# A change to a kernel

A Trainium2 kernel in raw Bass. Each change is traced through the code before it is run; then its result is given, and at the end why.

## The inputs

From the reference program:

~~~python
kernel_name = 'mk_gnn_preln_d2_gnn_r16_5cc7c0'
~~~

The reference program's inputs, by name, type and shape:

~~~text
x: float32 [3125, 768]
src: int32 [50000]
dst: int32 [50000]
L0_gnn_W1: float32 [768, 768]
L0_gnn_b1: float32 [768]
L0_gnn_W2: float32 [768, 768]
L0_gnn_b2: float32 [768]
L1_gnn_W_fc: float32 [64, 64]
L1_gnn_attn_l: float32 [12, 64]
L1_gnn_attn_r: float32 [12, 64]
L1_gnn_W_res: float32 [64, 64]
~~~

## The kernel

This version passes the check below. Parts that the changes do not touch are left out, as marked.

~~~python
from contextlib import ExitStack
import concourse.bass as bass
from concourse import mybir
F32 = mybir.dt.float32
BF16 = mybir.dt.bfloat16
I32 = mybir.dt.int32
ALU = mybir.AluOpType
ACT = mybir.ActivationFunctionType
ds = bass.ds
P = 128
N = 3125
D = 768
E = 50000
H = 12
DH = D // H
NT = -(-N // P)
LAST = N - (NT - 1) * P
KB = D // P
# ... lines 19 to 30 left out
UD = 32
US = P // UD
# ... lines 33 to 40 left out
QB = 6
QCAP = 120
# ... lines 43 to 45 left out
GB = D // US
# ... lines 47 to 59 left out
def gnn_kernel(nc, x, src, dst, w1t, b1, w2t, b2, wfc, wfct, attn_lt, attn_rt, wrest, out):
    ctx = ExitStack()
    def sb(stack, name, shape, dt=F32):
        return stack.enter_context(nc.sbuf_tensor(name, shape, dt))
    def pb(stack, name, cols=512, dt=F32):
        return stack.enter_context(nc.psum_tensor(name, [P, cols], dt))
    def sem(stack, name):
        return stack.enter_context(nc.semaphore(name))
# ... lines 68 to 74 left out
    with ctx:
# ... lines 76 to 85 left out
        ident = sb(ctx, "ident", [P, P])
# ... lines 87 to 89 left out
        passed = sem(ctx, "passed")
# ... lines 91 to 97 left out
        with ExitStack() as st:
# ... lines 99 to 201 left out
            with nc.Block() as block:
# ... lines 203 to 228 left out
                def _(eng):
# ... lines 230 to 235 left out
                    eng.memset(ident[:, :], 0.0).then_inc(s_pool, 1)
# ... lines 237 to 248 left out
                    eng.iota(iota0[:, :], pattern=[[1, UD]], base=0, channel_multiplier=0, allow_small_or_imprecise_dtypes=True).then_inc(u_const, 1)
# ... lines 250 to 255 left out
                    eng.affine_select(out=cum[:, :], in_=cum[:, :], compare_op=ALU.is_gt, fill=0.0, base=0,
                                      pattern=[[UD, US + 1]], channel_multiplier=-1).then_inc(u_fixed, 1)
# ... lines 258 to 274 left out
                def _(eng):
# ... lines 276 to 283 left out
                    eng.scalar_tensor_tensor(out=pack_f[:, :], in0=pack_d[:, :], scalar=float(1 << SHIFT), in1=pack_s[:, :], op0=ALU.mult, op1=ALU.add).then_inc(u_packed, 1)
                    with eng.Fori(0, HCOLS // HSTEP // 2) as i:
                        for par in range(2):
                            eng.wait_ge(s_hdone, i * 2 + par + 1)
                            for hot_, n, value in ((lo_hot, PH, lo), (hi_hot, 2 * NT, hi)):
                                eng.tensor_tensor(hot_[:, par, :, :], iota0b[:, 0:n].unsqueeze(1).to_broadcast([P, HSTEP, n]),
                                                  value[:, ds((i * 2 + par) * HSTEP, HSTEP)].unsqueeze(2).to_broadcast([P, HSTEP, n]), ALU.is_equal).then_inc(s_lo, 1)
                    for j in range(NT):
                        if j % XG == 0:
                            eng.wait_ge(s_x[j // XG], 32 if j == NT - XG else 16)
                        for h in range(2):
                            last = eng.bn_stats(stats[:, j, h, :], nodes[:, j, h * D // 2:(h + 1) * D // 2])
# ... lines 296 to 299 left out
                    eng.tensor_scalar(std[:, :], mv[:, :, 1], EPS, None, ALU.add).then_inc(s_var, 1)
                    eng.wait_ge(s_hdone, 3 + HCOLS // HSTEP)
                    link(eng.tensor_copy(counts[:, :], ps_h[:, 0:NT]))
                    eng.tensor_scalar(dinv[:, :], counts[:, :], 1.0, None, ALU.add).then_inc(s_var, 1)
# ... lines 304 to 307 left out
                    link(eng.tensor_tensor(sc[:, :], std[:, :], dinv[:, :], ALU.mult))
                    link(eng.scalar_tensor_tensor(out=bi[:, :], in0=mv[:, :, 0], scalar=-1.0, in1=sc[:, :], op0=ALU.mult, op1=ALU.mult))
# ... lines 310 to 317 left out
                    link(eng.tensor_reduce(tq[:, 1:2], over[:, :], mybir.AxisListType.X, ALU.add))
                    link(eng.tensor_scalar(over_m[:, :], n_of[:, :], float(MAIN), 0.0, ALU.subtract, ALU.max))
                    link(eng.tensor_reduce(fits[:, 1:2], over_m[:, :], mybir.AxisListType.X, ALU.add))
                    link(eng.tensor_scalar(fits[:, 0:1], fits[:, 1:2], float(P), None, ALU.is_le))
                    link(eng.tensor_scalar(fits[:, 1:2], fits[:, 0:1], -1.0, 1.0, ALU.mult, ALU.add))
                    link(eng.tensor_scalar(tq[:, 1:2], tq[:, 1:2], -1.0, 0.0, ALU.add, ALU.max))
                    link(eng.tensor_scalar(tq[:, 1:2], tq[:, 1:2], fits[:, 1:2], 1.0, ALU.mult, ALU.add))
                    eng.sem_inc(u_step, 1)
                    link(eng.tensor_scalar(share[:, :], over_m[:, :], float(-PART), fits[:, 0:1], ALU.add, ALU.mult))
                    link(eng.tensor_scalar(share[:, :], share[:, :], float(PART), None, ALU.add))
                    link(eng.memset(share0[:, 0:1], 0.0))
                    for s in range(1, US):
                        link(eng.tensor_tensor(share0[:, s:s + 1], share0[:, s - 1:s], share[:, s - 1:s], ALU.add))
                    eng.wait_ge(u_pe, 2)
                    link(eng.tensor_copy(base[:, :], ps_c[0:NT, 8:10]))
                    link(eng.tensor_tensor(qend[:, :], base[:, 1:2], tq[:, 1:2], ALU.add))
                    link(eng.tensor_scalar(past[:, :], quad_no[:, :], qend[:, 0:1], None, ALU.is_lt))
                    link(eng.scalar_tensor_tensor(out=owner[:, :], in0=quad_no[:, :], scalar=base[:, 1:2], in1=past[:, :], op0=ALU.is_ge, op1=ALU.mult))
                    link(eng.tensor_scalar(tq[:, 0:1], base[:, 1:2], float(CAP), None, ALU.mult))
                    link(eng.tensor_scalar(first_e[:, :], upto[:, 0:US], base[:, 0:1], tq[:, 0:1], ALU.add, ALU.subtract))
                    link(eng.tensor_scalar(rest_e[:, :], n_of[:, :], tq[:, 0:1], None, ALU.add))
                    link(eng.tensor_tensor(first_x[:, :], first_e[:, :], share0[:, :], ALU.subtract))
                    of_quad = owner[:, :].unsqueeze(2).to_broadcast([NT, QCAP, US])
                    eng.tensor_tensor(own_first[:, :, :, 0:CPU], owner[:, :].unsqueeze(2).unsqueeze(3).to_broadcast([NT, QCAP, US, CPU]),
                                      first_e[:, :].unsqueeze(1).unsqueeze(3).to_broadcast([NT, QCAP, US, CPU]), ALU.mult)
                    eng.tensor_tensor(own_first[:, :, :, CPU], of_quad, first_x[:, :].unsqueeze(1).to_broadcast([NT, QCAP, US]), ALU.mult)
                    eng.tensor_tensor(own_a[:, :, :, CPU], of_quad, share0[:, :].unsqueeze(1).to_broadcast([NT, QCAP, US]), ALU.mult)
                    link(eng.tensor_tensor(own_rest[:, :, :], rest_e[:, :].unsqueeze(1).to_broadcast([NT, QCAP, US]),
                                           steps[0:NT, :].unsqueeze(2).to_broadcast([NT, QCAP, US]), ALU.subtract))
                    link(eng.tensor_tensor(own_rest[:, :, :], own_rest[:, :, :], of_quad, ALU.mult))
                    link(eng.tensor_scalar(own_b[:, :, :, CPU], own_rest[:, :, :], float(MAIN), 0.0, ALU.subtract, ALU.max))
                    link(eng.tensor_tensor(own_b[:, :, :, CPU], own_b[:, :, :, CPU], share[:, :].unsqueeze(1).to_broadcast([NT, QCAP, US]), ALU.min))
                    link(eng.tensor_tensor(own_b[:, :, :, CPU], own_b[:, :, :, CPU], own_a[:, :, :, CPU], ALU.add))
# ... lines 351 to 354 left out
                    link(eng.tensor_scalar(pairs_i[:, 1:2], qptr[:, NT:NT + 1], float(2 * QB - 1), float(-(-(1 << 16) // (2 * QB))), ALU.add, ALU.mult))
                    link(eng.tensor_single_scalar(pairs_i[:, 0:1], pairs_i[:, 1:2], 16, ALU.arith_shift_right))
                    link(eng.tensor_tensor(row_e[:, :], ps_c[0:UR, 128:128 + QCAP // QB], steps[0:UR, 0::QB], ALU.add))
# ... lines 358 to 365 left out
                    with eng.Fori(0, pairs) as i:
                        for k in range(2):
# ... lines 368 to 373 left out
                            eng.tensor_tensor(out_u[:, :, :, 0:CPU], posn[:, :, 0:CPU].unsqueeze(1).to_broadcast([P, QB, US, CPU]),
                                              left[:, ds(q0, QB), :].unsqueeze(3).to_broadcast([P, QB, US, CPU]), ALU.is_ge)
                            place = posn[:, :, CPU].unsqueeze(1).to_broadcast([P, QB, US])
# ... lines 377 to 382 left out
                            eng.tensor_scalar(dst_u[:, :, :, :], both_i[:, :, :, :], SHIFT, UD - 1, ALU.arith_shift_right, ALU.bitwise_and)
                            eng.tensor_tensor(out_u[:, :, :, CPU], out_u[:, :, :, CPU], past_x[:, :, :], ALU.add)
                            eng.tensor_single_scalar(row_d[:, :], row_d[:, :], SHIFT, ALU.arith_shift_right).then_inc(u_dec, 1)
                            eng.wait_ge(u_dec, n0 + 2)
                            eng.scalar_tensor_tensor(out=src_x[:, :, :], in0=out_u[:, :, :, CPU], scalar=1.0, in1=src_u[:, :, :], op0=ALU.is_lt, op1=ALU.mult)
                            eng.scalar_tensor_tensor(out=units[:, ds(q0, QB), QC:TABLE].bitcast(BF16), in0=out_u[:, :, :, :].rearrange("p q s c -> p q (s c)"), scalar=-float(P),
                                                     in1=dst_u[:, :, :, :].rearrange("p q s c -> p q (s c)"), op0=ALU.mult, op1=ALU.add)
                            eng.tensor_tensor(same_f[:, :], row_d[:, 1:P + 1], row_d[:, 0:P], ALU.not_equal).then_inc(u_dec, 1)
                            eng.wait_ge(u_dec, n0 + 3)
                            eng.tensor_tensor(src_h[:, :, :], src_x[:, :, 0:2], src_x[:, :, 2:4], ALU.add)
                            eng.scalar_tensor_tensor(out=same_f[:, :], in0=row_no[:, :], scalar=ab[:, 0, ds(i * 2 + k, 1)], in1=same_f[:, :], op0=ALU.is_ge, op1=ALU.mult).then_inc(u_dec, 1)
                            eng.wait_ge(u_dec, n0 + 4)
                            eng.tensor_tensor(units[:, ds(q0, QB), QX:QC], src_h[:, :, 0:1], src_h[:, :, 1:2], ALU.add)
                            eng.scalar_tensor_tensor(out=same_f[:, :], in0=row_no[:, :], scalar=ab[:, 1, ds(i * 2 + k, 1)], in1=same_f[:, :], op0=ALU.is_lt, op1=ALU.mult).then_inc(u_dec, 1)
                            eng.wait_ge(u_dec, n0 + 5)
                            eng.tensor_scalar(same[:, ds(i * 2 + k, 1), :].rearrange("p a e -> p (a e)"), same_f[:, :], -BIG, None, ALU.mult).then_inc(u_dec, 1)
# ... lines 399 to 401 left out
                def _(eng):
# ... lines 403 to 406 left out
                    with eng.Fori(0, HCOLS // HSTEP // 2) as i:
                        for par in range(2):
                            eng.wait_ge(s_lo, (i * 2 + par) * 2 + 2)
                            for k in range(HSTEP):
                                for u in range(2):
                                    last = eng.matmul(ps_h[u * PH:(u + 1) * PH, 0:NT], lo_hot[:, par, k, :], hi_hot[:, par, k, :].rearrange("p (t u) -> p t u", u=2)[:, :, u],
                                                      start=False, stop=True, skip_group_check=True)
                            last.then_inc(s_hdone, 1)
                    eng.matmul(ps_h[:, 0:NT], zeros_b[:, :], zeros_b[:, 0:NT], start=False, stop=True,
                               skip_group_check=True).then_inc(s_hdone, 1)
# ... lines 417 to 422 left out
                    eng.transpose(ps_c[0:1, 64:64 + NT], base[:, 1:2], ident[0:NT, 0:NT])
                    eng.transpose(ps_c[0:1, 96:96 + NT], qend[:, :], ident[0:NT, 0:NT])
                    eng.matmul(ps_c[0:UR, 128:128 + QCAP // QB], offs[:, :, :, :].rearrange("p q s c -> p (q s c)"), ones[0:NT, 0:QCAP // QB], start=True, stop=False, skip_group_check=True)
                    for b in range(QCAP // QB):
                        last = eng.matmul(ps_c[0:UR, 128 + b:129 + b], own_first[:, b * QB:(b + 1) * QB, :, :].rearrange("p q s c -> p (q s c)"),
                                          ones[0:NT, 0:1], start=False, stop=True, skip_group_check=True)
# ... lines 429 to 432 left out
                    for n, of_row in enumerate((own_a, own_b)):
                        for b in range(QCAP // QB):
                            c0 = 32 + n * (QCAP // QB) + b
                            last = eng.matmul(ps_h[0:UR, c0:c0 + 1], of_row[:, b * QB:(b + 1) * QB, :, :].rearrange("p q s c -> p (q s c)"), ones[0:NT, 0:1],
                                              start=True, stop=True, skip_group_check=True)
# ... lines 438 to 440 left out
                    with eng.Fori(0, pairs) as i:
                        for k in range(2):
                            eng.wait_ge(u_rows[k], i * 16 + 16)
                            eng.transpose(ps_cols[k][:, 0:UR], rows[:, k, 1:P + 1], ident[0:UR, 0:UR]).then_inc(u_cols[k], 1)
# ... lines 445 to 474 left out
        ring = sb(by_conv, "ring_c", [P, QC, D])
        hots = [sb(by_conv, f"hots{k}", [P, n, UD]) for k, n in enumerate((2 * CPU, 2 * CPU, US))]
        slot = [sb(by_conv, f"slot_c{t}", [P, QH + t], I32) for t in range(2)]
        weights = [sb(by_conv, f"weights{k}", [P, KB, D]) for k in range(2)]
        biases = [sb(by_conv, f"biases{k}", [P, D]) for k in range(2)]
        zero2 = sb(by_conv, "zero2", [P, 2])
        s_w = [sem(by_conv, f"s_w{k}") for k in range(2)]
        def convolution(tag, table, layer, first):
            with ExitStack() as st:
                w, bias_b = weights[layer], biases[layer]
                sum_t = sb(st, f"sum_t{tag}", [P, KB, P])
# ... lines 486 to 504 left out
                def block_of(par, s, g):
                    c0 = (s // 2) * 512 + (s % 2) * GB
                    return ps_sum[par][g * UD:(g + 1) * UD, c0:c0 + GB]
                with nc.Block() as block:
                    @block.gpsimd
                    def _(eng):
                        def fetch(q, nu):
# ... lines 512 to 514 left out
                            for t in range(2):
                                eng.wait_ge(slot_ready[t], q + 1)
                                eng.sem_inc(passed, 1)
                                for s in range(2 * t, min(2 * t + 2, nu)):
                                    eng.wait_ge(unit_done[s], q + 1)
                                    eng.sem_inc(passed, 1)
# ... lines 521 to 523 left out
                            eng.sem_inc(passed, 1)
# ... lines 525 to 532 left out
                    def _(eng):
                        if first:
                            for k, (wt, bias) in enumerate(((w1t, b1), (w2t, b2))):
                                for g in range(US):
                                    eng.dma_start(weights[k][g * UD:(g + 1) * UD, :, :], wt[g * GB:(g + 1) * GB, :].rearrange("(b i) n -> i b n", i=UD)).then_inc(s_w[k], 16)
                                eng.dma_start(biases[k][:, :], bias.rearrange("(a n) -> a n", a=1).to_broadcast([P, D])).then_inc(s_w[k], 16)
# ... lines 539 to 581 left out
                    def _(eng):
# ... lines 583 to 585 left out
                        def add(par, s, hot, rows, start=False):
                            for g in range(US):
                                last = eng.matmul(block_of(par, s, g), hot, rows[:, g * GB:(g + 1) * GB], start=start, stop=True, skip_group_check=True)
                            return last
                        def step(j, par):
                            if has(j, 0):
# ... lines 592 to 595 left out
                                for b in range(2):
                                    eng.matmul(ps_sum[par][:, b * 512:b * 512 + 2], ident[:, :], zero2[:, :], start=True, stop=True, skip_group_check=True)
                                def visit(q):
                                    for s in range(units_of(j)):
                                        eng.wait_ge(hot_ready[s // 2], q + 1)
                                        eng.wait_ge(rows_in[s], q * (16 * CPU) + 16 * CPU)
                                        for c in range(CPU):
                                            last = add(par, s, hots[s // 2][:, (s % 2) * CPU + c, :], ring[:, s * CPU + c, :])
# ... lines 604 to 606 left out
                                    for s in range(units_of(j)):
                                        last = add(par, s, hots[2][:, s, :], ring[:, QX, :])
                                    last.then_inc(extra_done, 1)
                                quads_of(eng, j, visit)
                            if has(j, 1):
# ... lines 612 to 615 left out
                                for c0, n in HALVES:
                                    for k in range(KB):
                                        last = eng.matmul(ps_y[:, c0:c0 + n], sum_t[:, k, :], w[:, k, c0:c0 + n], start=(k == 0), stop=(k == KB - 1))
# ... lines 619 to 621 left out
                    def _(eng):
                        eng.memset(zero2[:, :], 0.0).then_inc(s_b, 1)
                        def next_hot(k, q):
                            dl = units[:, ds(q, 1), QC:TABLE].bitcast(BF16).rearrange("p a (s c) -> p (a s) c", c=UC)
                            if k < 2:
                                of = dl[:, 2 * k:2 * k + 2, 0:CPU].unsqueeze(3).to_broadcast([P, 2, CPU, UD])
                                eng.tensor_tensor(hots[k][:, :, :].rearrange("p (s c) d -> p s c d", c=CPU), iota0[:, :].unsqueeze(1).unsqueeze(2).to_broadcast([P, 2, CPU, UD]),
                                                  of, ALU.is_equal).then_inc(hot_ready[k], 1)
                            else:
                                eng.tensor_tensor(hots[2][:, :, :], iota0[:, :].unsqueeze(1).to_broadcast([P, US, UD]),
                                                  dl[:, :, CPU].unsqueeze(2).to_broadcast([P, US, UD]), ALU.is_equal).then_inc(hot_ready[2], 1)
                        def step(j, par):
                            if has(j, 0):
# ... lines 635 to 641 left out
                                for s in range(US):
                                    for g in range(US):
                                        block_ = block_of(par, s, g)
                                        last = eng.tensor_tensor(block_, block_, nodes[s * UD:(s + 1) * UD, ds(j, 1), g * GB:(g + 1) * GB].rearrange("p a d -> p (a d)"), ALU.add)
# ... lines 646 to 649 left out
                                for b in range(2):
                                    last = eng.transpose(sum_t[:, :, b * 2 * UD:(b + 1) * 2 * UD].rearrange("p k (s d) -> p s k d", d=UD),
                                                         ps_sum[par][:, b * 512:b * 512 + 2 * GB].rearrange("p (s k d) -> p s k d", s=2, d=UD))
                                last.then_inc(s_tr, 1)
                            if has(j, 1):
# ... lines 655 to 657 left out
                                if first:
                                    eng.scalar_tensor_tensor(out=node(jj), in0=ps_y[:, 0:D], scalar=dinv[:, ds(jj, 1)], in1=bias_b[:, :], op0=ALU.mult, op1=ALU.add).then_inc(s_b, 1)
                                else:
                                    eng.wait_ge(s_xl, jj * 16 + 16)
                                    eng.scalar_tensor_tensor(out=node(jj), in0=ps_y[:, 0:D], scalar=dinv[:, ds(jj, 1)], in1=node(jj), op0=ALU.mult, op1=ALU.add).then_inc(s_b, 1)
                                    eng.wait_ge(s_b, jj + 2)
                                    eng.tensor_tensor(node(jj), node(jj), bias_b[:, :], ALU.add).then_inc(s_o, 1)
                                    eng.wait_ge(s_o, jj + 1)
                                    for h in range(2):
                                        eng.bn_stats(stats2[:, ds(jj, 1), h, :].rearrange("p a s -> p (a s)"),
                                                     nodes[:, ds(jj, 1), h * D // 2:(h + 1) * D // 2].rearrange("p a d -> p (a d)"))
# ... lines 669 to 675 left out
        with ExitStack() as st:
# ... lines 677 to 679 left out
            wfc2 = sb(st, "wfc2", [DH, 2, DH])
            attn_t = sb(st, "attn_t", [DH, 2 * H])
            maps = sb(st, "maps", [P, KB, P + 4])
            blk = sb(st, "blk", [P, 2, DH])
            h2 = sb(st, "h2", [P, 2, D])
            h2_t = sb(st, "h2_t", [P, 2, D])
# ... lines 686 to 704 left out
            HK = KB // 2
# ... lines 706 to 709 left out
            with nc.Block() as block:
                @block.sync
                def _(eng):
# ... lines 713 to 717 left out
                    for q, w in ((0, wfct),):
                        eng.dma_start(blk[0:DH, q, :], w).then_inc(s_blk, 16)
                        eng.dma_start(blk[DH:P, q + 1, :], w).then_inc(s_blk, 16)
# ... lines 721 to 736 left out
                def _(eng):
                    link = chained(eng, s_dve)
                    eng.memset(maps[:, :, P:P + 4], 0.0)
                    for par in range(2):
                        eng.memset(heads_of(par)[:, :, DH], 1.0)
# ... lines 742 to 746 left out
                    eng.tensor_scalar(std[:, :], mv[:, :, 1], EPS, None, ALU.add).then_inc(s_var, 1)
                    eng.wait_ge(s_fold, 1)
                    for half, which in ((0, 0), (1, 1)):
                        rows = slice(half * DH, half * DH + DH)
# ... lines 751 to 755 left out
                    link(eng.tensor_copy(maps[:, :, 0:P], blk[:, :, :].rearrange("p a c -> p (a c)").unsqueeze(1).to_broadcast([P, KB, P])))
                    eng.wait_ge(s_sqrt, 1)
                    link(eng.reciprocal(std[:, :], std[:, :]))
                    link(eng.scalar_tensor_tensor(out=bi[:, :], in0=mv[:, :, 0], scalar=-1.0, in1=std[:, :], op0=ALU.mult, op1=ALU.mult))
                    eng.sem_inc(s_ready, 1)
                    def transposed(j, par, stored):
# ... lines 762 to 764 left out
                        eng.tensor_copy(h2_t[:, par, :], ps_t[:, 0:D]).then_inc(s_tc, 1)
                    def rest(j, par, half, stored):
# ... lines 767 to 770 left out
                        heads = slice(half * 2 * HK, (half + 1) * 2 * HK)
                        eng.tensor_copy(ft[:, par, H * FH + half * 2 * HK:H * FH + (half + 1) * 2 * HK].rearrange("p (k t) -> p k t", t=2), terms[:, :, 0:2])
                        eng.tensor_copy(a2[:, ds(j, 1), heads].rearrange("p a (k t) -> p (a k) t", t=2), terms[:, :, 2:4]).then_inc(s_r, 1)
                    def step(j, par, stored, turned, more=True):
                        rest(j, par, 0, stored)
                        if more:
                            transposed(j + 1, 1 - par, turned)
# ... lines 778 to 787 left out
                def _(eng):
# ... lines 789 to 793 left out
                    def features(j, par, stored):
                        for half in range(2):
# ... lines 796 to 798 left out
                            eng.activation(heads_of(par)[:, half * 2 * HK:(half + 1) * 2 * HK, 0:DH].rearrange("p (k t) c -> p k t c", t=2),
# ... lines 800 to 815 left out
                def _(eng):
# ... lines 817 to 819 left out
                    def transposes(j, par):
                        eng.wait_ge(s_h2, j + 1)
                        for k in range(KB):
                            last = eng.transpose(ps_t[:, k * P:(k + 1) * P], h2[:, par, k * P:(k + 1) * P], ident[:, :])
# ... lines 824 to 842 left out
        with ExitStack() as st:
            RB = QC * FROW
            PR = H // US
            GW = PR * FH
            GN = PR * DH
# ... lines 848 to 855 left out
            far_of = sb(st, "far_of", [P, UH])
            far = sb(st, "far", [P, 1])
            score = sb(st, "score", [UH, WIN])
            top = sb(st, "top_g", [UH, 1 + WIN])
            same = sb(st, "same_g", [UH, 1 + WIN], BF16)
            run = sb(st, "run", [UH, 1])
            ex = sb(st, "ex", [UH, 4])
            lift = sb(st, "lift", [UH, UD])
            lifts = sb(st, "lifts", [P, US * PR])
            first_of = sb(st, "first_of", [P, US, UH], BF16)
            head_of = sb(st, "head_of", [UH, US, US, PR])
            ident_b = sb(st, "ident_b", [P, P], BF16)
            nil = sb(st, "nil", [P, 2], BF16)
            rden = sb(st, "rden", [P, US, PR])
            o = sb(st, "o_g", [P, US, GN])
            turned = sb(st, "turned_g", [P, D])
            wres_b = sb(st, "wres_b", [P, P])
            ps_acc = pb(st, "ps_acc", US * 256)
            ps_w = pb(st, "ps_w", 512)
            ps_s = pb(st, "ps_s", 1024)
            ps_n = pb(st, "ps_n", 1024)
            landed = [[sem(st, f"landed{b}{s}") for s in range(US + 1)] for b in range(2)]
            slot_in = sem(st, "slot_in")
            same_in = sem(st, "same_in")
            turned_in = sem(st, "turned_in")
            wres_in = sem(st, "wres_in")
            out_st = sem(st, "out_st")
            g_const = sem(st, "g_const")
# ... lines 884 to 889 left out
            terms_in = sem(st, "terms_in")
            z_sum = sem(st, "z_sum")
            z_low = sem(st, "z_low")
            z_made = sem(st, "z_made")
            z_max = sem(st, "z_max")
            top_made = sem(st, "top_made")
            s_diff = sem(st, "s_diff")
            t_made = sem(st, "t_made")
            w_made = sem(st, "w_made")
            own_made = sem(st, "own_made")
            wx_made = sem(st, "wx_made")
            scaled = [sem(st, f"scaled{s}") for s in range(US + 1)]
            used = [sem(st, f"used{s}") for s in range(US + 1)]
            o_den = sem(st, "o_den")
            o_made = sem(st, "o_made")
            o_nat = sem(st, "o_nat")
            o_fin = sem(st, "o_fin")
            c_chain = sem(st, "c_chain")
            r_chain = sem(st, "r_chain")
            r_diff = sem(st, "r_diff")
            r_exp = sem(st, "r_exp")
            r_hot = sem(st, "r_hot")
            r_lift = sem(st, "r_lift")
            r_all = sem(st, "r_all")
            r_done = sem(st, "r_done")
            W0 = 3 * P
            given_w = ps_w[:, 0:UC * UH].rearrange("p (c r) -> p c r", r=UH)
            shared_w = ps_w[:, UC * UH:UC * UH + H]
            with_carry = ps_s[0:UH, W0 - 1:W0 + WIN]
            ps_ht = ps_s[:, 0:UC * P // 2].bitcast(BF16)
            ps_e = ps_s[:, 512:512 + UC * UH].rearrange("p (c r) -> p c r", r=UH)
            def window(c0, n):
                return ps_s[0:UH, W0 + c0:W0 + c0 + n]
            def acc_of(s, g):
                return ps_acc[g * UD:(g + 1) * UD, s * 256:s * 256 + GW]
            def by_subtile(width):
                return ps_acc[:, :].rearrange("p (s x) -> p s x", s=US)[:, :, 0:GW].rearrange("p s (r c) -> p s r c", c=FH)[:, :, :, 0:width]
# ... lines 927 to 932 left out
            def by_parity(eng, which, body):
                with eng.If(which < 1):
                    body(0)
                with eng.Else():
                    body(1)
            def rows_landed(eng, q, bounds, seen):
                last_q, total = bounds
                def of(nu):
                    def wait(b):
                        for s in range(nu):
# ... lines 943 to 946 left out
                with eng.If(eng.snap(last_q - q) < 1):
                    with eng.If(eng.snap(total - q) < 1):
                        eng.sem_inc(seen, 1)
                    with eng.Else():
                        of(LU)
                with eng.Else():
# ... lines 953 to 955 left out
            def tile_quads(eng, j, body):
                first = eng.value_load(qptr[0:1, ds(j, 1)], min_val=0, max_val=QMAX - 1)
                end = eng.value_load(qptr[0:1, ds(j + 1, 1)], min_val=1, max_val=QMAX)
                with eng.Fori(first, end) as q:
                    nth = eng.snap(q - first)
                    body(q, nth, eng.snap(end - q))
# ... lines 962 to 967 left out
            def has_before(j):
                return not isinstance(j, int) or j > 0
            with nc.Block() as block:
                @block.gpsimd
                def _(eng):
                    eng.memset(head_of[:, :, :, :], 0.0).then_inc(g_mask, 1)
                    eng.wait_ge(g_mask, 1)
                    for g in range(US):
                        last = eng.affine_select(out=head_of[:, g, :, :], in_=head_of[:, g, :, :], compare_op=ALU.not_equal, fill=1.0, base=-g * PR,
                                                 pattern=[[-H, US], [-1, PR]], channel_multiplier=1)
                    last.then_inc(g_const, 1)
                    def fetch(q, nu):
                        def gather(b):
# ... lines 981 to 984 left out
                            for s in list(range(nu - 1)) + [US, nu - 1]:
                                eng.wait_ge(used[s], q + 1)
                                eng.sem_inc(passed, 1)
# ... lines 988 to 996 left out
                def _(eng):
                    def load_slot(b, q):
                        eng.dma_start(slot[:, ds(b, 1), :], unit_table[:, ds(q, 1), :]).then_inc(slot_in, 16)
                    def load_same(q):
                        for s in range(US):
                            eng.dma_start(same[s * H:(s + 1) * H, 1:1 + WIN], same_table[ds(q, 1), s, :].to_broadcast([H, WIN])).then_inc(same_in, 16)
                    def load_turned(j):
                        eng.dma_start(turned[:, :], by_tile(turned_table)[:, ds(j, 1), :].rearrange("p a d -> p (a d)")).then_inc(turned_in, 16)
                    def store(jj):
                        eng.wait_ge(o_fin, jj + 2)
                        eng.sem_inc(passed, 1)
# ... lines 1008 to 1018 left out
                    for half in range(2):
                        eng.dma_start(wres_b[half * DH:(half + 1) * DH, half * DH:(half + 1) * DH], wrest).then_inc(wres_in, 16)
                    load_turned(0)
                    def step(j):
                        def follow(q, nth, left):
                            which = eng.snap(q % 2)
                            rows_landed(eng, q, bounds, passed)
                            eng.wait_ge(hot_made, q + 1)
                            eng.sem_inc(passed, 1)
                            eng.wait_ge(slot_in, q * 16 + 32)
                            eng.sem_inc(passed, 1)
                            load_slot(which, q + 2)
                            eng.wait_ge(top_made, q + 1)
                            eng.sem_inc(passed, 1)
                            eng.wait_ge(r_done, q + 2)
                            eng.sem_inc(passed, 1)
                            load_same(q + 1)
                        tile_quads(eng, j, follow)
                        if has_before(j):
# ... lines 1038 to 1043 left out
                    eng.sem_inc(passed, 1)
                    eng.wait_ge(slot_in, total * 16 + 32)
                    eng.sem_inc(passed, 1)
                    eng.wait_ge(out_st, NT * 16)
                @block.scalar
                def _(eng):
                    bounds = quad_bounds(eng)
                    eng.wait_ge(g_const, 2)
                    def a2_of(j):
                        for s in range(US):
                            r = slice(s * UD, (s + 1) * UD)
# ... lines 1055 to 1070 left out
                    def step(j):
                        mine = units_of(j) - 1
                        def follow(q, nth, left):
                            cast_hot(q, j)
                            with eng.If(nth < 1):
                                eng.sem_inc(r_exp, 1)
                            with eng.Else():
                                eng.wait_ge(r_diff, q + 1)
# ... lines 1079 to 1081 left out
                            eng.activation(weight[:, :, :], ps_e[:, 0:CPU, mine * H:(mine + 1) * H], ACT.Exp).then_inc(own_made, 1)
                            turn_hot(q + 1)
                            with eng.If(left < 2):
                                a2_of(j + 1)
                            with eng.Else():
                                eng.sem_inc(a2_made, 1)
                            eng.wait_ge(own_made, q + 1)
                            rows = ring[:, ds(eng.snap(eng.snap(q % 2) * RB + mine * CPU * FROW), CPU * FROW)]
# ... lines 1090 to 1095 left out
                            last.then_inc(scaled[mine], 1)
                        tile_quads(eng, j, follow)
                    turn_hot(0)
                    a2_of(0)
                    sloped(0)
                    tiles(eng, step)
                @block.tensor
                def _(eng):
                    for s in range(US + 1):
                        eng.sem_inc(used[s], 2)
                    eng.wait_ge(g_const, 2)
                    def natural(j):
                        eng.wait_ge(turned_in, j * 16 + 16)
                        eng.wait_ge(o_fin, j + 1)
                        eng.sem_inc(passed, 1)
                        for k in range(KB):
                            c0 = k // (KB // 2) * 512 + k % (KB // 2) * P
                            eng.matmul(ps_n[:, c0:c0 + P], turned[:, k * P:(k + 1) * P], wres_b[:, :], start=k % (KB // 2) == 0, stop=True, skip_group_check=True)
                        eng.wait_ge(o_made, j + 1)
                        eng.sem_inc(passed, 1)
                        for g in range(US):
                            for s in range(US):
                                c0 = g // 2 * 512 + g % 2 * GN
                                last = eng.matmul(ps_n[s * UD:(s + 1) * UD, c0:c0 + GN], ident[:, g * UD:(g + 1) * UD], o[:, s, :],
                                                  start=False, stop=True, skip_group_check=True)
                        last.then_inc(o_nat, 1)
                    def rescale(q, j):
                        eng.wait_ge(o_fin, j + 1)
                        eng.wait_ge(r_done, q + 1)
                        eng.sem_inc(passed, 1)
                        def first_hot(b):
                            for s in range(US):
                                last = eng.matmul(ps_n[0:UH, 0:UD], first_of[:, s, :], hot[:, b, 0, s * UD:(s + 1) * UD], start=s == 0, stop=s == US - 1)
                            last.then_inc(r_hot, 1)
                        by_parity(eng, eng.snap(q % 2), first_hot)
                        eng.wait_ge(r_lift, q + 1)
                        eng.sem_inc(passed, 1)
                        for g in range(US):
                            last = eng.matmul(ps_n[g * UD:(g + 1) * UD, 64:64 + US * PR], lift[:, :], head_of[:, g, :, :].rearrange("p s k -> p (s k)"), start=True, stop=True)
                        last.then_inc(r_all, 1)
                        eng.wait_ge(r_done, q + 2)
                        eng.sem_inc(passed, 1)
# ... lines 1138 to 1142 left out
                    def scores(q):
# ... lines 1144 to 1148 left out
                        eng.sem_inc(passed, 1)
                        eng.matmul(window(0, P), a2_blk[:, :], hot_t[:, 0, :], start=True, stop=True, skip_group_check=True)
                        eng.matmul(window(CPU * P, P), far[:, :].to_broadcast([P, UH]), ident[:, :], start=True, stop=True, skip_group_check=True)
                        eng.matmul(window(CPU * P, P), far_of[:, :], hot_t[:, CPU, :], start=False, stop=True, skip_group_check=True)
                        eng.matmul(window(P, CPU * P), a2_blk[:, :], hot_t[:, 1:UC, :].rearrange("p c e -> p (c e)"), start=False, stop=True, skip_group_check=True)
                        eng.wait_ge(terms_in, q + 1)
                        eng.sem_inc(passed, 1)
                        for c in range(UC):
                            last = eng.matmul(window(c * P, P), terms[:, c, :], ident[:, :], start=False, stop=True, skip_group_check=True)
                        last.then_inc(z_sum, 1)
                    def step(j):
                        nu = units_of(j)
                        def visit(q, nth, left):
                            eng.wait_ge(s_diff, q + 1)
                            eng.sem_inc(passed, 1)
                            for c in range(UC):
                                last = eng.transpose(ps_e[:, c, :], score[:, c * P:(c + 1) * P], ident[0:UH, 0:UH])
                            last.then_inc(t_made, 1)
                            by_parity(eng, eng.snap(q % 2), lambda b: turn_hot(q + 1, 1 - b))
                            with eng.If(nth < 1):
                                eng.sem_inc(r_hot, 1)
                                eng.sem_inc(r_all, 1)
                                if has_before(j):
                                    natural(j - 1)
                                for s in range(0, US, 2):
                                    eng.matmul(ps_acc[:, s * 256:s * 256 + 2], ident_b[:, :], nil[:, :], start=True, stop=True, skip_group_check=True)
                            with eng.Else():
                                rescale(q, j)
                            def unit(b, s):
                                eng.wait_ge(scaled[s], q + 1)
                                for c in range(CPU):
                                    x0 = b * RB + (s * CPU + c) * FROW
                                    for g in range(US):
                                        last = eng.matmul(acc_of(s, g), hot_f[:, c, s * UD:(s + 1) * UD], ring[:, x0 + g * GW:x0 + (g + 1) * GW],
                                                          start=False, stop=True, skip_group_check=True)
# ... lines 1184 to 1187 left out
                            def other_products(b):
                                for s in range(early_of(j), nu - 1):
# ... lines 1190 to 1192 left out
                                for s in range(nu):
                                    for g in range(US):
                                        last = eng.matmul(acc_of(s, g), hot_f[:, CPU, s * UD:(s + 1) * UD], ring[:, x0 + g * GW:x0 + (g + 1) * GW],
                                                          start=False, stop=True, skip_group_check=True)
                                last.then_inc(used[US], 1)
                                unit(b, nu - 1)
                            eng.wait_ge(hot_cast, q + 1)
                            eng.sem_inc(passed, 1)
# ... lines 1201 to 1209 left out
                def _(eng):
# ... lines 1211 to 1218 left out
                    eng.memset(wres_b[:, :], 0.0)
                    eng.memset(first_of[:, :, :], 0.0).then_inc(r_chain, 1)
                    eng.wait_ge(r_chain, 1)
                    for s in range(US):
                        eng.memset(first_of[0:1, s, s * H:(s + 1) * H], 1.0)
                        eng.memset(far_of[s * UD:(s + 1) * UD, s * H:(s + 1) * H], FAR)
                    eng.tensor_copy(ident_b[:, :], ident[:, :]).then_inc(g_const, 1)
                    eng.sem_inc(r_done, 1)
                    eng.sem_inc(o_fin, 1)
                    eng.wait_ge(g_const, 2)
                    def next_hot(q):
                        eng.wait_ge(slot_in, q * 16 + 16)
                        par = eng.snap(q % 2)
                        dl = slot[:, ds(par, 1), QC:TABLE].bitcast(BF16).rearrange("p a (s c) -> p c (a s)", c=UC)
                        eng.tensor_tensor(hot[:, ds(par, 1), :, :].rearrange("p a c (s d) -> p (a c) s d", d=UD), iota0[:, :].unsqueeze(1).unsqueeze(2).to_broadcast([P, UC, US, UD]),
                                          dl.unsqueeze(3).to_broadcast([P, UC, US, UD]), ALU.is_equal).then_inc(hot_made, 1)
                    def take_terms(q):
                        rows_landed(eng, q, bounds, passed)
                        given = ring[:, ds(eng.snap(eng.snap(q % 2) * RB), RB)].rearrange("p (c f) -> p c f", f=FROW)[:, :, H * FH:FROW]
                        eng.tensor_copy(terms[:, 0:CPU, :].rearrange("p c (s h) -> p s c h", h=H), given[:, 0:QX, :].rearrange("p (s c) h -> p s c h", c=CPU))
                        eng.tensor_copy(terms[:, CPU, :].rearrange("p (s h) -> p s h", h=H), given[:, QX:QC, :].to_broadcast([P, US, H])).then_inc(terms_in, 1)
                    def divide(j, q):
                        eng.wait_ge(used[units_of(j) - 1], q + 2)
                        eng.tensor_scalar(rden[:, :, :], by_subtile(FH)[:, :, :, DH], 0.5, None, ALU.max).then_inc(o_den, 1)
                        eng.wait_ge(o_den, j * 2 + 1)
                        eng.reciprocal(rden[:, :, :], rden[:, :, :]).then_inc(o_den, 1)
                        eng.wait_ge(o_den, j * 2 + 2)
                        eng.tensor_tensor(o[:, :, :].rearrange("p s (r c) -> p s r c", c=DH), by_subtile(DH), rden[:, :, :].unsqueeze(3).to_broadcast([P, US, PR, DH]), ALU.mult).then_inc(o_made, 1)
                    def finish(j):
                        eng.wait_ge(o_nat, j + 1)
                        halves = ps_n[:, :].rearrange("p (g x) -> p g x", g=2)[:, :, 0:2 * GN]
                        mine = node(j).rearrange("p (g x) -> p g x", g=2)
                        eng.scalar_tensor_tensor(out=mine, in0=halves, scalar=0.0, in1=mine, op0=ALU.max, op1=ALU.add).then_inc(o_fin, 1)
                    def carry(q):
                        eng.tensor_copy(run[:, :], top[:, WIN:1 + WIN]).then_inc(c_chain, 1)
                    def rescale(q, nu):
                        n0 = q * 3 + 1
                        eng.tensor_tensor(ex[:, 0:1], run[:, :], top[:, 1:2], ALU.subtract).then_inc(r_diff, 1)
                        eng.tensor_scalar(ex[:, 3:4], same[:, 1:2], -1.0, None, ALU.is_ge).then_inc(r_chain, 1)
                        eng.wait_ge(r_exp, q + 1)
                        eng.wait_ge(r_chain, n0 + 1)
                        eng.scalar_tensor_tensor(out=ex[:, 2:3], in0=ex[:, 1:2], scalar=-1.0, in1=ex[:, 3:4], op0=ALU.add, op1=ALU.mult).then_inc(r_chain, 1)
                        eng.wait_ge(r_chain, n0 + 2)
                        eng.wait_ge(r_hot, q + 1)
                        eng.tensor_scalar(lift[:, :], ps_n[0:UH, 0:UD], ex[:, 2:3], None, ALU.mult).then_inc(r_lift, 1)
                        eng.wait_ge(r_all, q + 1)
                        eng.tensor_scalar(lifts[:, :], ps_n[:, 64:64 + US * PR], 1.0, None, ALU.add).then_inc(r_chain, 1)
                        eng.wait_ge(r_chain, n0 + 3)
                        eng.wait_ge(used[nu - 1], q + 2)
                        sums = by_subtile(FH)
                        eng.tensor_tensor(sums, sums, lifts[:, :].rearrange("p (s r) -> p s r", r=PR).unsqueeze(3).to_broadcast([P, US, PR, FH]), ALU.mult).then_inc(r_done, 1)
                    def step(j):
                        nu = units_of(j)
                        def visit(q, nth, left):
                            with eng.If(nth < 1):
                                eng.sem_inc(c_chain, 1)
                            with eng.Else():
                                carry(q)
                            eng.wait_ge(z_low, q + 1)
                            eng.wait_ge(c_chain, q + 1)
                            eng.tensor_copy(with_carry[:, 0:1], run[:, :]).then_inc(z_made, 1)
                            eng.tensor_tensor(window(0, WIN), window(0, WIN), top[:, 1:1 + WIN], ALU.max).then_inc(z_made, 1)
                            eng.wait_ge(z_made, q * 2 + 2)
                            eng.wait_ge(same_in, q * (16 * US) + 16 * US)
                            eng.tensor_tensor_scan(top[:, :], same[:, :], with_carry, -BIG, ALU.add, ALU.max).then_inc(z_max, 1)
                            eng.wait_ge(z_max, q + 1)
                            back = slice(None, None, -1)
                            eng.tensor_tensor_scan(top[:, 0:WIN][:, back], same[:, 1:1 + WIN][:, back], top[:, 0:WIN][:, back], top[:, WIN:1 + WIN], ALU.add, ALU.max).then_inc(top_made, 1)
                            eng.wait_ge(top_made, q + 1)
                            eng.tensor_tensor(score[:, :], window(0, WIN), top[:, 1:1 + WIN], ALU.subtract).then_inc(s_diff, 1)
                            with eng.If(nth < 1):
                                eng.sem_inc(r_chain, 3)
                                for s in (r_diff, r_lift, r_done):
                                    eng.sem_inc(s, 1)
                                if has_before(j):
                                    divide(j - 1, q)
                            with eng.Else():
                                rescale(q, nu)
                            eng.wait_ge(w_made, q + 1)
                            par = eng.snap(q % 2)
                            rows = ring[:, ds(eng.snap(par * RB), RB)].rearrange("p (c f) -> p c f", f=FROW)[:, :, 0:H * FH].rearrange("p c (h x) -> p c h x", x=FH)
                            for s in range(nu - 1):
                                mine = rows[:, s * CPU:(s + 1) * CPU, :, :]
                                eng.tensor_tensor(mine, mine, given_w[:, 0:CPU, s * H:(s + 1) * H].unsqueeze(3).to_broadcast([P, CPU, H, FH]), ALU.mult).then_inc(scaled[s], 1)
                                if s == 0:
                                    eng.tensor_reduce(shared_w, given_w[:, CPU, :].rearrange("p (s h) -> p h s", h=H), mybir.AxisListType.X, ALU.add).then_inc(wx_made, 1)
                                if s == early_of(j) - 1:
                                    take_terms(q + 1)
                            eng.wait_ge(wx_made, q + 1)
                            shared = rows[:, QX, :, :]
                            eng.tensor_tensor(shared, shared, shared_w.unsqueeze(2).to_broadcast([P, H, FH]), ALU.mult).then_inc(scaled[US], 1)
                            if has_before(j):
                                with eng.If(nth < 1):
                                    finish(j - 1)
                            eng.wait_ge(hot_cast, q + 1)
                            next_hot(q + 2)
# ... lines 1315 to 1321 left out
                    divide(NT - 1, bounds[1])
                    finish(NT - 1)
def kernel(**inputs):
# ... lines 1325 to 1342 left out
    args.append(nc.dram_tensor("out_x", (N, D), F32, kind="ExternalOutput").ap())
# ... lines 1344 to 1346 left out
~~~

## The check

Each version is built for the chip and then run in the instruction-level simulator with its race detector on. The run must end, and the outputs must be finite and agree with the reference within bounds. A version can fail by a data race, a semaphore race, a deadlock, NaN or inf, wrong values, a read of memory that it has not written, or a refusal by the build. The simulator fills memory that was never written with NaN and refuses most reads of bytes that still belong to an earlier tile.

## Change 1, to the kernel above

~~~diff
--- before.py
+++ after.py
@@ -867,7 +867,7 @@
             ident_b = sb(st, "ident_b", [P, P], BF16)
             nil = sb(st, "nil", [P, 2], BF16)
             rden = sb(st, "rden", [P, US, PR])
-            o = sb(st, "o_g", [P, US, GN])
+            o = sb(st, "o_g", [P, D])
             turned = sb(st, "turned_g", [P, D])
             wres_b = sb(st, "wres_b", [P, P])
             ps_acc = pb(st, "ps_acc", US * 256)
@@ -901,7 +901,6 @@
             scaled = [sem(st, f"scaled{s}") for s in range(US + 1)]
             used = [sem(st, f"used{s}") for s in range(US + 1)]
             o_den = sem(st, "o_den")
-            o_made = sem(st, "o_made")
             o_nat = sem(st, "o_nat")
             o_fin = sem(st, "o_fin")
             c_chain = sem(st, "c_chain")
@@ -1110,14 +1109,7 @@
                         eng.sem_inc(passed, 1)
                         for k in range(KB):
                             c0 = k // (KB // 2) * 512 + k % (KB // 2) * P
-                            eng.matmul(ps_n[:, c0:c0 + P], turned[:, k * P:(k + 1) * P], wres_b[:, :], start=k % (KB // 2) == 0, stop=True, skip_group_check=True)
-                        eng.wait_ge(o_made, j + 1)
-                        eng.sem_inc(passed, 1)
-                        for g in range(US):
-                            for s in range(US):
-                                c0 = g // 2 * 512 + g % 2 * GN
-                                last = eng.matmul(ps_n[s * UD:(s + 1) * UD, c0:c0 + GN], ident[:, g * UD:(g + 1) * UD], o[:, s, :],
-                                                  start=False, stop=True, skip_group_check=True)
+                            last = eng.matmul(ps_n[:, c0:c0 + P], turned[:, k * P:(k + 1) * P], wres_b[:, :], start=k % (KB // 2) == 0, stop=True, skip_group_check=True)
                         last.then_inc(o_nat, 1)
                     def rescale(q, j):
                         eng.wait_ge(o_fin, j + 1)
@@ -1240,15 +1232,22 @@
                     def divide(j, q):
                         eng.wait_ge(used[units_of(j) - 1], q + 2)
                         eng.tensor_scalar(rden[:, :, :], by_subtile(FH)[:, :, :, DH], 0.5, None, ALU.max).then_inc(o_den, 1)
-                        eng.wait_ge(o_den, j * 2 + 1)
+                        eng.wait_ge(o_den, j * 3 + 1)
                         eng.reciprocal(rden[:, :, :], rden[:, :, :]).then_inc(o_den, 1)
-                        eng.wait_ge(o_den, j * 2 + 2)
-                        eng.tensor_tensor(o[:, :, :].rearrange("p s (r c) -> p s r c", c=DH), by_subtile(DH), rden[:, :, :].unsqueeze(3).to_broadcast([P, US, PR, DH]), ALU.mult).then_inc(o_made, 1)
+                        eng.wait_ge(o_den, j * 3 + 2)
+                        for s in range(US):
+                            for g in range(US):
+                                r = slice(g * UD, (g + 1) * UD)
+                                eng.tensor_tensor(o[s * UD:(s + 1) * UD, g * GN:(g + 1) * GN].rearrange("p (r c) -> p r c", c=DH), by_subtile(DH)[r, s, :, :],
+                                                  rden[r, s, :].unsqueeze(2).to_broadcast([UD, PR, DH]), ALU.mult)
                     def finish(j):
                         eng.wait_ge(o_nat, j + 1)
                         halves = ps_n[:, :].rearrange("p (g x) -> p g x", g=2)[:, :, 0:2 * GN]
                         mine = node(j).rearrange("p (g x) -> p g x", g=2)
-                        eng.scalar_tensor_tensor(out=mine, in0=halves, scalar=0.0, in1=mine, op0=ALU.max, op1=ALU.add).then_inc(o_fin, 1)
+                        all_of = o[:, :].rearrange("p (g x) -> p g x", g=2)
+                        eng.tensor_tensor(all_of, halves, all_of, ALU.add).then_inc(o_den, 1)
+                        eng.wait_ge(o_den, j * 3 + 3)
+                        eng.scalar_tensor_tensor(out=mine, in0=all_of, scalar=0.0, in1=mine, op0=ALU.max, op1=ALU.add).then_inc(o_fin, 1)
                     def carry(q):
                         eng.tensor_copy(run[:, :], top[:, WIN:1 + WIN]).then_inc(c_chain, 1)
                     def rescale(q, nu):
~~~

### Trace

1. The diff in order.
 - `o`: `[P, US, GN]` becomes `[P, D]`.
 - Semaphore `o_made` is removed.
 - `natural` (TensorE): the `o_made` wait and the 16 identity matmuls from `o` into `ps_n` go. `o_nat` is now raised by the last `turned` × `wres_b` matmul.
 - `divide` (VectorE): the `o_den` waits use stride 3. One multiply with `o_made` becomes 16 multiplies of 32 partitions, with no increment.
 - `finish` (VectorE): a new add of `ps_n` into `o` increments `o_den`. After a wait for `j * 3 + 3`, the last op reads `o` instead of PSUM.

2. Shapes of `o`. D = 768, H = 12, US = 128 // 32 = 4, so PR = 3, DH = 64 and GN = 192. The old row held 4·192 = 768 floats and the new one holds 768, so space does not change. The 16 blocks `o[s*32:(s+1)*32, g*192:(g+1)*192]` cover all 128 partitions and all 768 columns. No unwritten byte reaches `all_of`.

3. Does the new layout match the removed matmuls? The old product with `ident[:, g*UD:(g+1)*UD]` moved rows g·32.. of `o[:, s, :]` to partitions s·32.., columns `g // 2 * 512 + g % 2 * GN`. The new code moves partitions g·32.. of subtile s to partitions s·32.., columns g·192. `halves` takes columns 0:384 of each 512-column half, so g = 2 sits at index 384 in both forms. The addressing agrees.

4. Are the operands legal? In each of the 16 multiplies, in0 is PSUM at quadrant g and in1 is `rden` in SBUF at quadrant g, with the output in SBUF at quadrant s. There is one PSUM input and only one SBUF tensor input, so the two-SBUF-input quadrant hazard does not arise. The add in `finish` has one PSUM input and one SBUF input, both from partition 0. The last op has two SBUF inputs, both starting at partition 0. Shapes are `[32, 3, 64]` and `[128, 2, 384]` on all sides.

5. Do the `o_den` counts hold? For j = 0, `divide` raises it to 1 and 2, and `finish` raises it to 3 and waits for 3. For j = 1 the waits are 4 and 5, then 6. For j = 24 they are 73 and 74, then 75. The order is `divide(j - 1, q)`, `finish(j - 1)`, then the next `divide`, all on VectorE, so each count has a single source. Nothing hangs here.

6. Is `ps_n` free when `natural` writes it, and complete when `finish` reads it? `natural(j)` waits `o_fin >= j + 1`, which is `finish(j - 1)` plus the initial increment. `finish(j)` waits `o_nat >= j + 1`, attached to the last matmul. Matmuls complete in program order, so that wait covers all six. This access is ordered.

7. What else did the removed `eng.wait_ge(o_made, j + 1)` order? In `visit` on TensorE, with `nth < 1`, the order is `natural(j - 1)`, then
 `eng.matmul(ps_acc[:, s * 256:s * 256 + 2], ident_b[:, :], nil[:, :], start=True, ...)` for s = 0 and 2. These write columns 0:2 and 512:514 of `ps_acc` and clear the written-bits of both banks. `divide(j - 1, q)` on VectorE reads `by_subtile`, whose s = 0 and s = 2 parts start at exactly columns 0 and 512. Formerly `o_made` was raised by the multiply that ended those reads, and TensorE waited for it before the opening matmuls.

8. Does another wait still order them? Take the first quad of tile 1. TensorE has passed `s_diff >= q + 1`, which VectorE raises with the `score` subtract, before `divide(0, q)`. Then come the transposes, `turn_hot`, and `natural(0)` with `turned_in >= 16` and `o_fin >= 1`, the latter met by the initial `eng.sem_inc(o_fin, 1)`. The opening matmuls follow directly. VectorE, after `s_diff`, runs `sem_inc(r_chain, 3)`, the three increments, and `divide(0, q)`. After the `used` wait, `divide` itself raises only `o_den`, and no printed TensorE wait uses `o_den`. The later `scaled[s]` waits in `unit` come after the opening matmuls, so they order only the accumulating products. The `turn_hot` body is left out, but it stands before `natural` and is also called for ordinary quads. No printed line makes it depend on this `divide`.

9. A middle tile, j = 12, gives the same picture. `natural(11)` waits `o_fin >= 12`, which is `finish(10)`, and says nothing about `divide(11, q)`. The two chains meet at `s_diff` and then run free: six short matmuls on one side, two small ops and 16 multiplies reading PSUM on the other. The write to `ps_acc` and its reads share bank, quadrants and bytes. The Trainium skill's PSUM page states that a TensorE write and a VectorE read of one bank and quadrant at the same time is a collision error, and that the hardware does not arbitrate. The suspicion stands.

10. Are the writes of `o` visible to the new read in `finish`? Inside the loop, `wait_ge(wx_made, q + 1)` lies between them. It waits on a later `tensor_reduce` of the same strict-FIFO engine; since LAST = 53 needs two units, that reduce runs even in the last tile. At the tail, `divide(NT - 1, bounds[1])` is followed directly by `finish(NT - 1)`. Its only wait before the read is `o_nat >= 25`, which TensorE now raises without seeing `o`. The last multiply writes `o[96:128, 576:768]` and the next instruction reads it. The Trainium skill's VectorE page says the drain between ops does not make a same-engine read-after-write safe. This is a second unordered pair.

11. Weighing. Layout, shapes, engine rules and counts all hold, so a build refusal or hang is not indicated. The `ps_acc` reset against `divide` is unordered at every tile from tile 1 onward and is met first. The tail read of `o` is unordered as well. Zeroed columns in the quotient might also corrupt values, but only on some timings and only at the end. The forecast is a data race on `ps_acc`, reported at the first tile change.

Verdict before the run: it fails with a data race (chance of passing: 3 in 100).

### Result

The version failed with a data race.

~~~text
PsumBankConflict: PSUM bank conflict (core 0): PE WRITE(ps_acc) and the earlier DVE READ(ps_acc) both use PSUM bank 0, partitions 0-31, and nothing orders them: the earlier instruction is DVE instruction #1686 and engine PE is only synchronized with DVE instructions through #1679.
Prior Instruction I-8346 : DVE TensorTensor out=[dt.float32@o_g_set+24576:[[768, 32], [1, 192]]] in=[dt.float32@ps_acc_set+256:[[1024, 32], [65, 3], [1, 64]], dt.float32@rden_set+3:[[12, 32], [1, 3], [0, 64]]] op=AluOpType.mult 
Current Instruction I-7476 :  PE Matmult out=[dt.float32@ps_acc_set:[[1024, 128], [1, 2]]] in=[dt.bfloat16@nil_set:[[2, 128], [1, 2]], dt.bfloat16@ident_b_set:[[128, 128], [1, 128]]] start_tensor_calc=True stop_tensor_calc=True tile_size=(128, 128) tile_position=(0, 0) 
~~~

## Trying a fix

Steps 7 to 9 found this fault. PE's opening `nil` matmul (I-7476) writes `ps_acc` bank 0 while DVE multiply #1686 (I-8346) still reads it; PE is synchronized only through #1679. `o_made` must again end `divide`. Step 10's unordered read of `o` needs the same count in `finish`.

~~~diff
--- before.py
+++ after.py
@@ -902,4 +902,5 @@
             used = [sem(st, f"used{s}") for s in range(US + 1)]
             o_den = sem(st, "o_den")
+            o_made = sem(st, "o_made")
             o_nat = sem(st, "o_nat")
             o_fin = sem(st, "o_fin")
@@ -1112,4 +1113,6 @@
                             last = eng.matmul(ps_n[:, c0:c0 + P], turned[:, k * P:(k + 1) * P], wres_b[:, :], start=k % (KB // 2) == 0, stop=True, skip_group_check=True)
                         last.then_inc(o_nat, 1)
+                        eng.wait_ge(o_made, j + 1)
+                        eng.sem_inc(passed, 1)
                     def rescale(q, j):
                         eng.wait_ge(o_fin, j + 1)
@@ -1239,7 +1242,9 @@
                             for g in range(US):
                                 r = slice(g * UD, (g + 1) * UD)
-                                eng.tensor_tensor(o[s * UD:(s + 1) * UD, g * GN:(g + 1) * GN].rearrange("p (r c) -> p r c", c=DH), by_subtile(DH)[r, s, :, :],
-                                                  rden[r, s, :].unsqueeze(2).to_broadcast([UD, PR, DH]), ALU.mult)
+                                last = eng.tensor_tensor(o[s * UD:(s + 1) * UD, g * GN:(g + 1) * GN].rearrange("p (r c) -> p r c", c=DH), by_subtile(DH)[r, s, :, :],
+                                                         rden[r, s, :].unsqueeze(2).to_broadcast([UD, PR, DH]), ALU.mult)
+                        last.then_inc(o_made, 1)
                     def finish(j):
+                        eng.wait_ge(o_made, j + 1)
                         eng.wait_ge(o_nat, j + 1)
                         halves = ps_n[:, :].rearrange("p (g x) -> p g x", g=2)[:, :, 0:2 * GN]
~~~

The sixteenth multiply raises `o_made` once per tile, and VectorE's queue order puts the other fifteen before it. TensorE then waits for `j + 1` before it reopens `ps_acc`, and `finish` waits for the same count before reading `o`. `divide` waits only on earlier `used` counts, so no cycle appears, and the `o_den` stride stays three. A second fault in left-out lines, or a block multiply across quadrants, remains the smaller risk. Chance of passing: 88 in 100.

The patched version passed the check.

The run confirms that the patch passes the check; it was not run on a chip. It cures the fault and keeps the 16 identity matmuls out. The opening matmuls can no longer run beside the reads of `divide`. The try's "while DVE multiply #1686 (I-8346) still reads it" says more than the message, which shows that nothing orders the two accesses and not that they overlapped in the run. The wait in `finish` was not tested alone and, by step 10, is needed only at the tail. That rests on the trace, because `units_of` and TensorE's tail call of `natural` stand in left-out lines. The forecast's "`divide` waits only on earlier `used` counts" is false: it also waits on `o_den`, which VectorE itself raises.

## Why change 1 failed

The deciding rule comes from the message and the Trainium skill's PSUM page: a TensorE write and a VectorE read of one bank and quadrant need an order between them, whether or not they share bytes. Before the change, TensorE's `eng.wait_ge(o_made, j + 1)` supplied that order, because the multiply that ended the reads raised `o_made`. A chip is harmed whenever the two accesses overlap in time.

The trace in hindsight. The forecast before the run was right, and by the real cause. Steps 7 to 9 decided it.

Step 11 is false in "only at the end"; that the damage depends on timing is true. The opening matmuls run at each of the 24 tile changes (j = 1 to 24), and none follows the last `divide`.

The result settles the doubt about the left-out `turn_hot` body in step 8: it brought TensorE no order after these reads. The message does not name the tile, so "first tile change" stays likely. The tail read of `o` in step 10 was never reported by a run; the patched version orders it with the `o_made` wait in `finish`.

To carry over. When a change deletes a consumer together with its semaphore wait, list every later instruction that the wait also ordered, on that engine and on engines that wait for it, look for another wait that still orders each, and compare PSUM accesses by bank and quadrant rather than by bytes alone.
